# DLRM tower: embedding gathers, pairwise attention pooling and a three-layer MLP

A Trainium2 kernel in raw Bass, and a series of changes to it. Each change is traced through the code, then its result is given.

The kernel works through 1024 samples in eight tiles of 128; for each tile the Pool queue gathers 33 embedding rows per sample into `rows`, and PE transposes them so that ACT can copy them into `fields`. Each tile then takes 16 iterations of eight rows: the DVE writes pairwise products into `inner`, PE multiplies them by the attention weights into `main_psum`, ACT applies the relu into `fm`, and PE accumulates scores in `scores_psum`. While tile T runs, the softmax and the eight `final` steps of tile T - 1 and the gathers of tile T + 1 are interleaved with it, and the embeddings take a round trip through DRAM scratch to be laid out for the weighted sums in `side_psum`. After the last tile PE and ACT run the three-layer tower in `main_psum`. All order between engines comes from explicit semaphores with cumulative counts.

## The inputs

The reference program's inputs, by name, type and shape:

~~~text
r_gnn_feature: float32 [1024, 128]
ids: int32 [1024, 33]
tbl_0: float32 [1250, 128]
tbl_1: float32 [1000, 128]
tbl_2: float32 [125000, 128]
tbl_3: float32 [1250, 128]
tbl_4: float32 [1000, 128]
tbl_5: float32 [1250, 128]
tbl_6: float32 [1000, 128]
tbl_7: float32 [1000, 128]
tbl_8: float32 [12500, 128]
tbl_9: float32 [1000, 128]
tbl_10: float32 [1250, 128]
tbl_11: float32 [1000, 128]
tbl_12: float32 [1250, 128]
tbl_13: float32 [1250, 128]
tbl_14: float32 [1250, 128]
tbl_15: float32 [1000, 128]
tbl_16: float32 [1250, 128]
tbl_17: float32 [1250, 128]
tbl_18: float32 [12500, 128]
tbl_19: float32 [1000, 128]
tbl_20: float32 [1250, 128]
tbl_21: float32 [1000, 128]
tbl_22: float32 [1000, 128]
tbl_23: float32 [12500, 128]
tbl_24: float32 [1250, 128]
tbl_25: float32 [1250, 128]
tbl_26: float32 [12500, 128]
tbl_27: float32 [12500, 128]
tbl_28: float32 [1000, 128]
tbl_29: float32 [1000, 128]
tbl_30: float32 [1000, 128]
tbl_31: float32 [12500, 128]
tbl_32: float32 [12500, 128]
W_top1: float32 [384, 512]
b_top1: float32 [512]
W_top2: float32 [512, 256]
b_top2: float32 [256]
W_top3: float32 [256, 1]
L0_rec_attn_W: float32 [128, 128]
L0_rec_attn_b: float32 [128]
~~~

## The kernel

This version passes the check below.

~~~python
import concourse.bass as bass
from concourse import mybir
from contextlib import ExitStack
BATCH, FIELDS, DIM, GNN = 1024, 33, 128, 128
VOCAB = [1250, 1000, 125000, 1250, 1000, 1250, 1000, 1000, 12500, 1000, 1250, 1000, 1250, 1250, 1250, 1000, 1250,
         1250, 12500, 1000, 1250, 1000, 1000, 12500, 1250, 1250, 12500, 12500, 1000, 1000, 1000, 12500, 12500]
HIDDEN1, HIDDEN2 = 512, 256
def dlrm_tower_kernel(nc, gnn_t, ids, tables, w_top1, b_top1, w_top2, b_top2, w_top3, attn_w_t, attn_b, out):
    fp32, fp32r, int32, uint32 = mybir.dt.float32, mybir.dt.float32r, mybir.dt.int32, mybir.dt.uint32
    ALU, ACT, AX = mybir.AluOpType, mybir.ActivationFunctionType, mybir.AxisListType
    P = 128
    TILES = BATCH // P
    SHIFTS = (FIELDS - 1) // 2
    PAIRS = SHIFTS * FIELDS
    HALF = PAIRS // 2
    WRAPPED = FIELDS + SHIFTS
    GROUPS, QUADS = 4, P // 4
    ITERS = QUADS // 2
    ROWS = 2 * GROUPS
    UNITS = ROWS // 2
    FINAL = 16
    FSTEPS = P // FINAL
    CHUNK = FINAL // 2
    EVEN = FIELDS + 1
    PARTS = 3 * FIELDS
    TGROUPS = (FIELDS + 3) // 4
    SPLIT = UNITS - 1
    LOW_PART_STEPS = 3
    LOW_FIELDS = FIELDS // LOW_PART_STEPS
    STEP_SLOTS = 8
    U_WEIGHTS, U_FINAL, U_NEXT = 2, 3, 12
    U_LOOKUPS = 11
    GATHERS = FIELDS // U_LOOKUPS
    SPLIT = UNITS // 2
    FULL = UNITS - SPLIT
    LOW_PART_STEPS = 3
    LOW_FIELDS = FIELDS // LOW_PART_STEPS
    STEP_SLOTS = 6
    assert GATHERS * U_LOOKUPS == FIELDS and U_NEXT + 1 + LOW_PART_STEPS == ITERS and U_FINAL + FSTEPS < U_NEXT
    low_scratch = nc.dram_tensor("low_scratch", (BATCH, FIELDS, DIM), fp32).ap()
    raw_scratch = nc.dram_tensor("raw_scratch", (BATCH, FIELDS, DIM), fp32).ap()
    with ExitStack() as ctx:
        def sb(name, shape, dt=fp32):
            return ctx.enter_context(nc.sbuf_tensor(name, shape, dt))
        def sem(name):
            return ctx.enter_context(nc.semaphore(name))
        index = sb("index", [P, FIELDS], int32)
        rows = sb("rows", [P, FIELDS, DIM])
        low = sb("low", [P, 2, LOW_FIELDS, DIM])
        fields = sb("fields", [P, 2, P, WRAPPED])
        inner = sb("inner", [P, UNITS, 2, PAIRS])
        inner_high = sb("inner_high", [P, SPLIT, 2, PAIRS], fp32r)
        inner_low = sb("inner_low", [P, SPLIT, 2, PAIRS], fp32r)
        fm = sb("fm", [P, 2, GROUPS, PAIRS])
        gnn = sb("gnn", [P, BATCH])
        gnn_col = sb("gnn_col", [P, 2, GROUPS, QUADS])
        zeros = sb("zeros", [P, GROUPS])
        weights = sb("weights", [P, FIELDS * (WRAPPED + 1)])
        weight_parts = sb("weight_parts", [P, FIELDS, PARTS], fp32r)
        weights_t = sb("weights_t", [P, EVEN, P], fp32r)
        field_parts = sb("field_parts", [P, 2, CHUNK, DIM], fp32r)
        weighted = sb("weighted", [P, FINAL, FIELDS])
        attn_out = sb("attn_out", [P, BATCH])
        ident = sb("ident", [P, P])
        attn_w = sb("attn_w", [P, GNN])
        attn_w_high = sb("attn_w_high", [P, GNN], fp32r)
        attn_w_low = sb("attn_w_low", [P, GNN], fp32r)
        attn_bias = sb("attn_bias", [P, 1])
        w1 = sb("w1", [P, 3, HIDDEN1])
        w2 = sb("w2", [P, HIDDEN1 // P, HIDDEN2])
        w3 = sb("w3", [P, HIDDEN2 // P])
        b1 = sb("b1", [P, HIDDEN1 // P])
        b2 = sb("b2", [P, HIDDEN2 // P])
        neg_max = sb("neg_max", [P, 2])
        total = sb("total", [P, 2])
        result = sb("result", [1, BATCH])
        h1 = fields[:, :, :, :].rearrange("p a b f -> p (a b f)")[:, 0:4 * BATCH].rearrange("p (m b) -> p m b", m=4)
        h2 = rows[:, :, :].rearrange("p f d -> p (f d)")[:, 0:2 * BATCH].rearrange("p (m b) -> p m b", m=2)
        main_psum = ctx.enter_context(nc.psum_tensor("main_psum", [P, 2, 2, 512], fp32))
        scores_psum = ctx.enter_context(nc.psum_tensor("scores_psum", [P, 2, 512], fp32))
        side_psum = ctx.enter_context(nc.psum_tensor("side_psum", [P, 2, 512], fp32))
        index_loaded = sem("index_loaded")
        consts_loaded = sem("consts_loaded")
        tower_loaded = sem("tower_loaded")
        gathered = sem("gathered")
        raw_stored = sem("raw_stored")
        low_stored = [sem(f"low_stored{half}") for half in range(2)]
        LOW_STORES = (2 * 16, 16)
        parts_loaded = [sem(f"parts_loaded{c}") for c in range(2)]
        last_parts_loaded = [sem(f"last_parts_loaded{c}") for c in range(STEP_SLOTS)]
        stored = sem("stored")
        ident_zeroed = sem("ident_zeroed")
        ident_made = sem("ident_made")
        buffers_cleared = sem("buffers_cleared")
        full_ready = sem("full_ready")
        staged = sem("staged")
        high_made = sem("high_made")
        split_ready = sem("split_ready")
        attn_w_split = sem("attn_w_split")
        main_done = sem("main_done")
        relu_done = sem("relu_done")
        gnn_col_cleared = sem("gnn_col_cleared")
        gnn_col_ready = sem("gnn_col_ready")
        scored = sem("scored")
        max_ready = sem("max_ready")
        neg_max_ready = sem("neg_max_ready")
        exp_done = sem("exp_done")
        softmax_step = sem("softmax_step")
        parts_ready = sem("parts_ready")
        weights_filled = sem("weights_filled")
        weights_copied = sem("weights_copied")
        final_filled = sem("final_filled")
        final_multiplied = sem("final_multiplied")
        final_summed = sem("final_summed")
        ONE = 1
        fields_filled = sem("fields_filled")
        fields_copied = sem("fields_copied")
        fields_wrapped = sem("fields_wrapped")
        low_masked = sem("low_masked")
        low_made = sem("low_made")
        w1_summed = sem("w1_summed")
        layer_filled = sem("layer_filled")
        layer_copied = sem("layer_copied")
        waits_passed = sem("waits_passed")
        SOFTMAX_STEPS = 4
        TOWER_COLUMNS = [slice(0, BATCH // 2), slice(BATCH // 2, BATCH - P), slice(BATCH - P, BATCH)]
        TOWER_JOBS = [(cols, layer, m) for cols in TOWER_COLUMNS
                      for layer, outputs in enumerate((HIDDEN1 // P, HIDDEN2 // P, 1)) for m in range(outputs)]
        TOWER_LAST = len(TOWER_JOBS) * 2 // 3
        TOWER_EARLY = HIDDEN1 // P
        step_banks = (side_psum, scores_psum)
        def last_slot(slot):
            if slot < 2:
                return field_parts[:, slot, :, :]
            buffer, at = ((inner_high, slot - 2) if slot < 4 else (inner_low, slot - 4))
            flat = buffer[:, :, :, :].rearrange("p u r q -> p (u r q)")
            return flat[:, CHUNK * DIM * at:CHUNK * DIM * (at + 1)].rearrange("p (b d) -> p b d", d=DIM)
        def wait(eng, semaphore, value):
            if not isinstance(value, int) or value > 0:
                eng.wait_ge(semaphore, value)
        def wait_apart(eng, *waits):
            for semaphore, value in waits:
                eng.wait_ge(semaphore, value)
                eng.sem_inc(waits_passed, 1)
        block = ctx.enter_context(nc.Block())
        @block.sync
        def _(sp):
            def load_index(T):
                sp.dma_start(index[:, :], ids[bass.ts(T, P), :]).then_inc(index_loaded, 16)
            def load_parts(T):
                wait_apart(sp, (raw_stored, 16 * (T + 1)),
                           *((low_stored[half], LOW_STORES[half] * (T + 1)) for half in range(2)))
                with sp.Fori(0, FSTEPS) as k:
                    sp.wait_ge(final_filled, FSTEPS * T + k + ONE)
                    for c in range(2):
                        for part, source in enumerate((raw_scratch, low_scratch, raw_scratch)):
                            src = source[bass.ds(P * T + FINAL * k + CHUNK * c, CHUNK), :, :]
                            dst = field_parts[part * FIELDS:(part + 1) * FIELDS, c, :, :].bitcast(fp32)
                            sp.dma_start(dst, src.rearrange("b j d -> j b d")).then_inc(parts_loaded[c], 16)
            def store_rows(T):
                sp.wait_ge(gathered, 16 * FIELDS * (T + 1))
                sp.dma_start(raw_scratch[bass.ts(T, P), :, :], rows[:, :, :]).then_inc(raw_stored, 16)
                for third in range(LOW_PART_STEPS):
                    n = LOW_PART_STEPS * T + third
                    wait_apart(sp, (low_made, n + 1))
                    dst = low_scratch[bass.ts(T, P), LOW_FIELDS * third:LOW_FIELDS * (third + 1), :]
                    sp.dma_start(dst, low[:, third % 2, :, :]).then_inc(low_stored[third % 2], 16)
            def tile(T, has_prev, has_next):
                if has_next:
                    load_index(T + 1)
                if has_prev:
                    load_parts(T - 1)
                if has_next:
                    store_rows(T + 1)
            load_index(0)
            sp.dma_start(attn_w[:, :], attn_w_t).then_inc(consts_loaded, 16)
            sp.dma_start(attn_bias[:, :], attn_b).then_inc(consts_loaded, 16)
            sp.dma_start(gnn[:, :], gnn_t).then_inc(consts_loaded, 16)
            sp.dma_start(w1[:, :, :], w_top1.rearrange("(k p) n -> p k n", p=P)).then_inc(tower_loaded, 16)
            sp.dma_start(w2[:, :, :], w_top2.rearrange("(k p) n -> p k n", p=P)).then_inc(tower_loaded, 16)
            sp.dma_start(w3[:, :], w_top3).then_inc(tower_loaded, 16)
            sp.dma_start(b1[:, :], b_top1).then_inc(tower_loaded, 16)
            sp.dma_start(b2[:, :], b_top2).then_inc(tower_loaded, 16)
            store_rows(0)
            tile(0, False, True)
            with sp.Fori(1, TILES - 1) as T:
                tile(T, True, True)
            tile(TILES - 1, True, False)
            T = TILES - 1
            sp.wait_ge(raw_stored, 16 * TILES)
            for half in range(2):
                sp.wait_ge(low_stored[half], LOW_STORES[half] * TILES)
            sp.wait_ge(main_done, BATCH)
            sp.wait_ge(final_filled, FSTEPS * T + ONE)
            for chunk in range(2 * FSTEPS):
                slot = chunk % STEP_SLOTS
                if chunk >= STEP_SLOTS:
                    sp.wait_ge(final_filled, FSTEPS * T + (chunk - STEP_SLOTS) // 2 + 1 + ONE)
                for part, source in enumerate((raw_scratch, low_scratch, raw_scratch)):
                    src = source[P * T + CHUNK * chunk:P * T + CHUNK * (chunk + 1), :, :]
                    dst = last_slot(slot)[part * FIELDS:(part + 1) * FIELDS, :, :].bitcast(fp32)
                    sp.dma_start(dst, src.rearrange("b j d -> j b d")).then_inc(last_parts_loaded[slot], 16)
            sp.wait_ge(layer_copied, len(TOWER_JOBS))
            sp.dma_start(out.rearrange("b o -> o b"), result[:, :]).then_inc(stored, 16)
            sp.wait_ge(stored, 16)
        @block.gpsimd
        def _(pool):
            def gather(T, f):
                if f == 0:
                    wait(pool, index_loaded, 16 * (T + 1))
                    if not (isinstance(T, int) and T == 0):
                        wait_apart(pool, (fields_filled, TGROUPS * T), (raw_stored, 16 * T),
                                   (low_made, LOW_PART_STEPS * T))
                nc.gpsimd.indirect_dma_start(
                    out=rows[:, f, :], out_offset=None, in_=tables[f],
                    in_offset=bass.IndirectOffsetOnAxis(ap=index[:, f:f + 1], axis=0)).then_inc(gathered, 16)
            def set_column(T, u, s, first=False):
                t = 2 * u + s
                before = QUADS - 2 + s if first else t - 2
                if not first or not (isinstance(T, int) and T == 0):
                    wait_apart(pool, (scored, 2 * (ITERS * T + u) + s - 1))
                nc.gpsimd.tensor_copy(gnn_col[:, s, :, bass.ds(before, 1)].rearrange("p g o -> p (g o)"),
                                      zeros[:, :]).then_inc(gnn_col_cleared, 1)
                nc.gpsimd.tensor_copy(gnn_col[:, s, :, bass.ds(t, 1)].rearrange("p g o -> p (g o)"),
                                      gnn[:, bass.ts(T, P)].rearrange("p (g t) -> p g t", g=GROUPS)
                                      [:, :, bass.ds(t, 1)].rearrange("p g o -> p (g o)")).then_inc(gnn_col_ready, 1)
            def tile(T, has_next):
                for u in range(U_LOOKUPS):
                    for s in range(2):
                        set_column(T, u, s, u == 0)
                    if has_next:
                        for f in range(GATHERS * u, GATHERS * (u + 1)):
                            gather(T + 1, f)
                with pool.Fori(U_LOOKUPS, ITERS) as u:
                    for s in range(2):
                        set_column(T, u, s)
            for f in range(FIELDS):
                gather(0, f)
            nc.gpsimd.memset(ident[:, :], 0.0).then_inc(ident_zeroed, 1)
            nc.gpsimd.memset(zeros[:, :], 0.0)
            nc.gpsimd.memset(gnn_col[:, :, :, :], 0.0).then_inc(ident_zeroed, 1)
            pool.wait_ge(ident_zeroed, 2)
            nc.gpsimd.affine_select(out=ident[:, :], in_=ident[:, :], compare_op=ALU.not_equal, fill=1.0, base=0,
                                    pattern=[[-1, P]], channel_multiplier=1).then_inc(ident_made, 1)
            pool.wait_ge(consts_loaded, 48)
            tile(0, True)
            with pool.Fori(1, TILES - 1) as T:
                tile(T, True)
            tile(TILES - 1, False)
        @block.vector
        def _(dve):
            def wrap_fields(T):
                dve.wait_ge(fields_copied, TGROUPS * (T + 1))
                f = fields[:, bass.ds(T % 2, 1), :, :].rearrange("p o b f -> p (o b) f")
                nc.vector.tensor_copy(f[:, :, FIELDS:WRAPPED], f[:, :, 0:SHIFTS]).then_inc(fields_wrapped, 1)
                dve.wait_ge(fields_wrapped, T + 1)
            def product(T, u, n):
                t = 2 * u + n // 2
                it = ITERS * T + u
                if not (isinstance(it, int) and it == 0):
                    if n % 2 == 0:
                        dve.wait_ge(main_done, ROWS * (it - 1) + 2 * (n + 1))
                    else:
                        dve.wait_ge(split_ready, SPLIT * (it - 1) + n // 2 + 1)
                start = (T % 2) * (P * WRAPPED) + (GROUPS // 2 * (n % 2) * QUADS + t) * WRAPPED
                row = 2 * P * WRAPPED
                left = bass.AP(fields, start, [[row, P], [QUADS * WRAPPED, 2], [0, SHIFTS], [1, FIELDS]])
                right = bass.AP(fields, start + 1, [[row, P], [QUADS * WRAPPED, 2], [1, SHIFTS], [1, FIELDS]])
                nc.vector.tensor_tensor(inner[:, n, :, :].rearrange("p r (k i) -> p r k i", k=SHIFTS), left, right,
                                        ALU.mult).then_inc(staged if n % 2 else full_ready, 1)
            def remainder(T, u, n):
                it = ITERS * T + u
                dve.wait_ge(high_made, SPLIT * it + n // 2 + 1)
                nc.vector.tensor_tensor(inner_low[:, n // 2, :, :], inner[:, n, :, :],
                                        inner_high[:, n // 2, :, :].bitcast(fp32), ALU.subtract).then_inc(split_ready, 1)
            def iteration(T, u, after=None, between=(), first=None):
                steps = dict(enumerate(between))
                if first:
                    first()
                for n in range(UNITS):
                    if n % 2 == 0:
                        product(T, u, n)
                    else:
                        remainder(T, u, n)
                        if after:
                            product(*after, n)
                    if steps.get(n):
                        steps[n]()
            def make_low(T, third):
                n = LOW_PART_STEPS * T + third
                part = rows[:, LOW_FIELDS * third:LOW_FIELDS * (third + 1), :]
                to = low[:, third % 2, :, :]
                wait(dve, low_stored[third % 2], LOW_STORES[third % 2] * T + (16 if third == 2 else 0))
                nc.vector.tensor_scalar(to.bitcast(uint32), part.bitcast(uint32), 0xFFFFF000, None,
                                        ALU.bitwise_and).then_inc(low_masked, 1)
                dve.wait_ge(low_masked, n + 1)
                nc.vector.tensor_tensor(to, part, to, ALU.subtract).then_inc(low_made, 1)
            square = weights[:, 0:FIELDS * WRAPPED].rearrange("p (i j) -> p i j", j=WRAPPED)
            def softmax_max(T):
                dve.wait_ge(scored, QUADS * (T + 1))
                nc.vector.tensor_reduce(neg_max[:, 0:1], scores_psum[:, :, 0:HALF], AX.XY, ALU.max).then_inc(max_ready, 1)
                dve.wait_ge(max_ready, T + 1)
                nc.vector.tensor_scalar(neg_max[:, 1:2], neg_max[:, 0:1], -1.0, None, ALU.mult).then_inc(neg_max_ready, 1)
            def softmax_norm(T):
                dve.wait_ge(exp_done, T + 1)
                nc.vector.reciprocal(total[:, 1:2], total[:, 0:1]).then_inc(softmax_step, 1)
                dve.wait_ge(softmax_step, SOFTMAX_STEPS * T + 1)
                nc.vector.tensor_scalar(weights[:, 0:FIELDS * WRAPPED], weights[:, 0:FIELDS * WRAPPED], total[:, 1:2],
                                        100.0, ALU.mult, ALU.mult).then_inc(softmax_step, 1)
                dve.wait_ge(softmax_step, SOFTMAX_STEPS * T + 2)
                nc.vector.tensor_copy(square[:, SHIFTS + 1:FIELDS, 0:SHIFTS],
                                      square[:, SHIFTS + 1:FIELDS, FIELDS:WRAPPED]).then_inc(softmax_step, 1)
            def softmax_high(T):
                dve.wait_ge(softmax_step, SOFTMAX_STEPS * T + 3)
                nc.vector.tensor_copy(
                    weight_parts[:, :, 0:2 * FIELDS].rearrange("p i (c j) -> p i c j", c=2),
                    square[:, :, None, 0:FIELDS].to_broadcast([P, FIELDS, 2, FIELDS])).then_inc(softmax_step, 1)
            def softmax_low(T):
                dve.wait_ge(softmax_step, SOFTMAX_STEPS * T + 4)
                nc.vector.tensor_tensor(weight_parts[:, :, 2 * FIELDS:PARTS], square[:, :, 0:FIELDS],
                                        weight_parts[:, :, 0:FIELDS].bitcast(fp32), ALU.subtract).then_inc(parts_ready, 1)
            def final(T, k, banks=side_psum):
                step = FSTEPS * T + k
                dve.wait_ge(final_filled, step + 1 + ONE)
                dve.wait_ge(final_summed, step + ONE)
                f = fields[:, bass.ds(T % 2, 1), bass.ds(FINAL * k, FINAL), 0:FIELDS].rearrange(
                    "p o (c b) f -> p (o c) b f", c=2)
                nc.vector.tensor_tensor(
                    weighted[:, :, :].rearrange("p (c b) f -> p c b f", c=2),
                    banks[:, :, 0:CHUNK * EVEN].rearrange("p c (b f) -> p c b f", f=EVEN)[:, :, :, 0:FIELDS],
                    f, ALU.mult).then_inc(final_multiplied, 1)
                dve.wait_ge(final_multiplied, step + 1 + ONE)
                nc.vector.tensor_reduce(attn_out[:, bass.ds(P * T + FINAL * k, FINAL)], weighted[:, :, :], AX.X,
                                        ALU.add).then_inc(final_summed, 1)
            def tile(T, has_prev, has_next):
                iteration(T, 0, (T, 1))
                if has_prev:
                    iteration(T, 1, (T, 2), (lambda: softmax_max(T - 1), lambda: softmax_norm(T - 1),
                                             lambda: softmax_high(T - 1)))
                    iteration(T, 2, (T, 3), (lambda: softmax_low(T - 1),))
                else:
                    iteration(T, 1, (T, 2))
                    iteration(T, 2, (T, 3))
                iteration(T, U_FINAL, (T, U_FINAL + 1))
                iteration(T, U_FINAL + 1, (T, U_FINAL + 2))
                with dve.Fori(U_FINAL + 2, U_NEXT + 1) as u:
                    iteration(T, u, (T, u + 1), first=(lambda: final(T - 1, u - (U_FINAL + 2))) if has_prev else None)
                if has_prev:
                    wait_apart(dve, (weights_filled, TGROUPS * T))
                if has_next:
                    wait_apart(dve, (gathered, 16 * FIELDS * (T + 2)))
                for third in range(LOW_PART_STEPS):
                    u = U_NEXT + 1 + third
                    low_step = lambda: make_low(T + 1, third)
                    if u < ITERS - 1:
                        iteration(T, u, (T, u + 1), (low_step,) if has_next else ())
                    elif has_next:
                        iteration(T, u, (T + 1, 0), (lambda: wrap_fields(T + 1), None, low_step))
                    else:
                        iteration(T, u)
            dve.sem_inc(final_multiplied, ONE)
            dve.sem_inc(final_summed, ONE)
            nc.vector.memset(weights[:, :], 0.0)
            nc.vector.memset(weights_t[:, :, :].bitcast(fp32), 0.0).then_inc(buffers_cleared, 1)
            dve.wait_ge(consts_loaded, 48)
            nc.vector.tensor_copy(attn_w_high[:, :], attn_w[:, :]).then_inc(attn_w_split, 1)
            dve.wait_ge(attn_w_split, 1)
            nc.vector.tensor_tensor(attn_w_low[:, :], attn_w[:, :], attn_w_high[:, :].bitcast(fp32),
                                    ALU.subtract).then_inc(attn_w_split, 1)
            dve.wait_ge(tower_loaded, 80)
            nc.vector.tensor_tensor(w1[:, 0, :], w1[:, 0, :], w1[:, 2, :], ALU.add).then_inc(w1_summed, 1)
            dve.wait_ge(gathered, 16 * FIELDS)
            for third in range(LOW_PART_STEPS):
                make_low(0, third)
            wrap_fields(0)
            for n in (1, 3):
                product(0, 0, n)
            tile(0, False, True)
            with dve.Fori(1, TILES - 1) as T:
                tile(T, True, True)
            tile(TILES - 1, True, False)
            softmax_max(TILES - 1)
            softmax_norm(TILES - 1)
            softmax_high(TILES - 1)
            softmax_low(TILES - 1)
            for k in range(FSTEPS):
                final(TILES - 1, k, step_banks[k % 2])
        @block.scalar
        def _(act):
            def relu(T, u, b):
                n = P * T + ROWS * u + b
                s, g = b // GROUPS, b % GROUPS
                act.wait_ge(main_done, n + 1)
                if g == 0:
                    wait(act, scored, 2 * (ITERS * T + u) + s - 1)
                nc.scalar.activation(fm[:, s, g, :].rearrange("p (c h) -> p c h", c=2), main_psum[:, b % 2, :, 0:HALF],
                                     ACT.Relu, bias=attn_bias[:, 0:1]).then_inc(relu_done, 1)
            def exponentials(T):
                act.wait_ge(neg_max_ready, T + 1)
                at = weights[:, :].rearrange("p (i w) -> p w i", w=WRAPPED + 1)[:, 1:1 + SHIFTS, :]
                nc.scalar.activation(at.rearrange("p (c k) i -> p c k i", c=2),
                                     scores_psum[:, :, 0:HALF].rearrange("p c (k i) -> p c k i", i=FIELDS),
                                     ACT.Exp, bias=neg_max[:, 1:2], accum_out=total[:, 0:1]).then_inc(exp_done, 1)
            def copy_weights(T, m):
                n = min(4, FIELDS - 4 * m)
                act.wait_ge(weights_filled, TGROUPS * T + m + 1)
                nc.scalar.activation(weights_t[0:PARTS, 4 * m:4 * m + n, :],
                                     side_psum[0:PARTS, m % 2, 0:n * P].rearrange("p (i b) -> p i b", b=P),
                                     ACT.Copy).then_inc(weights_copied, 1)
            def copy_fields(T, m):
                n = min(4, FIELDS - 4 * m)
                act.wait_ge(fields_filled, TGROUPS * T + m + 1)
                f = fields[:, bass.ds(T % 2, 1), :, 4 * m:4 * m + n].rearrange("p o b f -> p f (o b)")
                nc.scalar.activation(f, side_psum[:, m % 2, 0:n * P].rearrange("p (f b) -> p f b", b=P),
                                     ACT.Copy).then_inc(fields_copied, 1)
            def high(T, u, n):
                it = ITERS * T + u
                act.wait_ge(staged, SPLIT * it + n // 2 + 1)
                if not (isinstance(it, int) and it == 0):
                    act.wait_ge(main_done, ROWS * (it - 1) + 2 * (n + 1))
                nc.scalar.activation(inner_high[:, n // 2, :, :], inner[:, n, :, :], ACT.Copy).then_inc(high_made, 1)
            def iteration(T, u, after=None, also=None):
                for b in range(ROWS):
                    relu(T, u, b)
                    if after and b % 4 == 3:
                        high(*after, b // 2)
                    if also:
                        also(b)
                if also:
                    also(ROWS)
            def tile(T, has_prev, has_next):
                def after_scores(b):
                    if b == GROUPS:
                        exponentials(T - 1)
                iteration(T, 0, (T, 1), after_scores if has_prev else None)
                iteration(T, 1, (T, 2))
                iteration(T, U_WEIGHTS, (T, U_WEIGHTS + 1), (lambda m: copy_weights(T - 1, m)) if has_prev else None)
                with act.Fori(U_FINAL, U_NEXT) as u:
                    iteration(T, u, (T, u + 1))
                if has_prev:
                    act.wait_ge(final_multiplied, FSTEPS * T + ONE)
                iteration(T, U_NEXT, (T, U_NEXT + 1), (lambda m: copy_fields(T + 1, m)) if has_next else None)
                with act.Fori(U_NEXT + 1, ITERS - 1) as u:
                    iteration(T, u, (T, u + 1))
                iteration(T, ITERS - 1, (T + 1, 0) if has_next else None)
            def tower(job):
                cols, layer, m = TOWER_JOBS[job]
                width = cols.stop - cols.start
                act.wait_ge(layer_filled, job + 1)
                if layer == 2:
                    nc.scalar.activation(result[0:1, cols], main_psum[0:1, job % 2, 0, 0:width],
                                         ACT.Copy).then_inc(layer_copied, 1)
                else:
                    to, bias = ((h1, b1), (h2, b2))[layer]
                    nc.scalar.activation(to[:, m, cols], main_psum[:, job % 2, 0, 0:width], ACT.Relu,
                                         bias=bias[:, m:m + 1]).then_inc(layer_copied, 1)
            for m in range(TGROUPS):
                copy_fields(0, m)
            act.wait_ge(consts_loaded, 48)
            act.wait_ge(buffers_cleared, 1)
            for n in (1, 3):
                high(0, 0, n)
            tile(0, False, True)
            with act.Fori(1, TILES - 1) as T:
                tile(T, True, True)
            tile(TILES - 1, True, False)
            exponentials(TILES - 1)
            act.wait_ge(tower_loaded, 80)
            for job in range(TOWER_EARLY):
                tower(job)
            for m in range(TGROUPS):
                copy_weights(TILES - 1, m)
            for job in range(TOWER_EARLY, len(TOWER_JOBS)):
                tower(job)
        @block.tensor
        def _(pe):
            def main(T, u, b):
                n = P * T + ROWS * u + b
                unit, row = b // 2, b % 2
                if row == 0:
                    it = ITERS * T + u
                    if unit % 2 == 0:
                        pe.wait_ge(full_ready, FULL * it + unit // 2 + 1)
                    else:
                        pe.wait_ge(split_ready, SPLIT * it + unit // 2 + 1)
                wait(pe, relu_done, n - 1)
                for c in range(2):
                    half = slice(c * HALF, (c + 1) * HALF)
                    if unit % 2 == 0:
                        passes = [(attn_w, inner[:, unit, row, half])]
                    else:
                        high, low_ = inner_high[:, unit // 2, row, half], inner_low[:, unit // 2, row, half]
                        passes = [(attn_w_high, high), (attn_w_low, high), (attn_w_high, low_)]
                    for i, (w, x) in enumerate(passes):
                        last = nc.tensor.matmul(main_psum[:, b % 2, c, 0:HALF], w[:, :], x, start=i == 0,
                                                stop=i == len(passes) - 1)
                last.then_inc(main_done, 1)
            def score(T, u, s, start=False, stop=False):
                q = 2 * (ITERS * T + u) + s
                pe.wait_ge(relu_done, GROUPS * (q + 1))
                pe.wait_ge(gnn_col_ready, q + 1)
                if start:
                    wait(pe, exp_done, T)
                for c in range(2):
                    for g in range(GROUPS):
                        last = nc.tensor.matmul(scores_psum[QUADS * g:QUADS * (g + 1), c, 0:HALF], gnn_col[:, s, g, :],
                                                fm[:, s, g, c * HALF:(c + 1) * HALF], start=start, stop=stop)
                last.then_inc(scored, 1)
            def transpose_weights(T, m):
                if m == 0:
                    pe.wait_ge(parts_ready, T + 1)
                    pe.wait_ge(fields_copied, TGROUPS * (TILES if isinstance(T, int) else T + 2))
                elif m >= 2:
                    pe.wait_ge(weights_copied, TGROUPS * T + m - 1)
                for i in range(4 * m, min(4 * m + 4, FIELDS)):
                    last = nc.tensor.transpose(side_psum[0:PARTS, m % 2, (i - 4 * m) * P:(i - 4 * m + 1) * P],
                                               weight_parts[:, i, :].bitcast(fp32), ident[:, :])
                last.then_inc(weights_filled, 1)
            def transpose_fields(T, m):
                if m == 0:
                    pe.wait_ge(gathered, 16 * FIELDS * (T + 1))
                    if not (isinstance(T, int) and T <= 1):
                        pe.wait_ge(final_multiplied, FSTEPS * (T - 1) + ONE)
                    else:
                        wait(pe, fields_copied, TGROUPS * T)
                elif m >= 2:
                    pe.wait_ge(fields_copied, TGROUPS * T + m - 1)
                for f in range(4 * m, min(4 * m + 4, FIELDS)):
                    last = nc.tensor.transpose(side_psum[:, m % 2, (f - 4 * m) * P:(f - 4 * m + 1) * P],
                                               rows[:, f, :], ident[:, :])
                last.then_inc(fields_filled, 1)
            def final(T, k, c):
                step = FSTEPS * T + k
                if c == 0:
                    pe.wait_ge(weights_copied, TGROUPS * (T + 1))
                    pe.wait_ge(final_multiplied, step + ONE)
                pe.wait_ge(parts_loaded[c], 48 * (step + 1))
                for b in range(CHUNK):
                    at = weights_t[0:PARTS, :, bass.ds(FINAL * k + CHUNK * c + b, 1)].rearrange("p i o -> p (i o)")
                    last = nc.tensor.matmul(side_psum[:, c, EVEN * b:EVEN * (b + 1)],
                                            field_parts[0:PARTS, c, b, :], at, start=True, stop=True)
                if c == 1:
                    last.then_inc(final_filled, 1)
            def last_final(k):
                step = FSTEPS * (TILES - 1) + k
                pe.wait_ge(final_multiplied, step - 1 + ONE)
                for c in range(2):
                    chunk = 2 * k + c
                    pe.wait_ge(last_parts_loaded[chunk % STEP_SLOTS], 48 * (chunk // STEP_SLOTS + 1))
                    for b in range(CHUNK):
                        last = nc.tensor.matmul(step_banks[k % 2][:, c, EVEN * b:EVEN * (b + 1)],
                                                last_slot(chunk % STEP_SLOTS)[0:PARTS, b, :],
                                                weights_t[0:PARTS, :, CHUNK * chunk + b], start=True, stop=True)
                last.then_inc(final_filled, 1)
            def iteration(T, u, before=None, also=None, step=None):
                for b in range(ROWS):
                    main(T, u, b)
                    if b == 1 and before:
                        score(*before, 1, stop=isinstance(u, int) and u == 0)
                    if b == GROUPS + 1:
                        score(T, u, 0, start=isinstance(u, int) and u == 0)
                    if also:
                        also(b)
                    if b % GROUPS == GROUPS - 1 and step is not None:
                        final(T - 1, step, b // GROUPS)
                if also:
                    also(ROWS)
            def tile(T, has_prev, has_next):
                iteration(T, 0, (T - 1, ITERS - 1) if has_prev else None)
                iteration(T, 1, (T, 0))
                iteration(T, U_WEIGHTS, (T, U_WEIGHTS - 1), (lambda m: transpose_weights(T - 1, m)) if has_prev else None)
                with pe.Fori(U_FINAL, U_FINAL + FSTEPS) as u:
                    iteration(T, u, (T, u - 1), step=u - U_FINAL if has_prev else None)
                for u in range(U_FINAL + FSTEPS, U_NEXT):
                    iteration(T, u, (T, u - 1))
                iteration(T, U_NEXT, (T, U_NEXT - 1), (lambda m: transpose_fields(T + 1, m)) if has_next else None)
                with pe.Fori(U_NEXT + 1, ITERS) as u:
                    iteration(T, u, (T, u - 1))
            pe.sem_inc(final_filled, ONE)
            pe.wait_ge(ident_made, 1)
            for m in range(TGROUPS):
                transpose_fields(0, m)
            pe.wait_ge(consts_loaded, 48)
            pe.wait_ge(attn_w_split, 2)
            tile(0, False, True)
            with pe.Fori(1, TILES - 1) as T:
                tile(T, True, True)
            tile(TILES - 1, True, False)
            score(TILES - 1, ITERS - 1, 1, stop=True)
            def tower(job):
                cols, layer, m = TOWER_JOBS[job]
                if layer == 0:
                    terms = [(w1[:, 0, m * P:(m + 1) * P], gnn[:, cols]), (w1[:, 1, m * P:(m + 1) * P], attn_out[:, cols])]
                elif layer == 1:
                    terms = [(w2[:, k, m * P:(m + 1) * P], h1[:, k, cols]) for k in range(HIDDEN1 // P)]
                else:
                    terms = [(w3[:, k:k + 1], h2[:, k, cols]) for k in range(HIDDEN2 // P)]
                if layer > 0 and m == 0:
                    pe.wait_ge(layer_copied, job)
                else:
                    wait(pe, layer_copied, job - 1)
                outputs = 1 if layer == 2 else P
                for i, (w, x) in enumerate(terms):
                    last = nc.tensor.matmul(main_psum[0:outputs, job % 2, 0, 0:cols.stop - cols.start], w, x,
                                            start=i == 0, stop=i == len(terms) - 1)
                last.then_inc(layer_filled, 1)
            pe.wait_ge(tower_loaded, 80)
            pe.wait_ge(w1_summed, 1)
            pe.wait_ge(relu_done, BATCH)
            pe.wait_ge(final_summed, FSTEPS * (TILES - 1) + ONE)
            for job in range(TOWER_EARLY):
                tower(job)
            for m in range(TGROUPS):
                transpose_weights(TILES - 1, m)
            pe.wait_ge(weights_copied, TGROUPS * TILES)
            job = TOWER_EARLY
            for k in range(FSTEPS):
                last_final(k)
                if job < TOWER_LAST:
                    tower(job)
                    job += 1
            for job in range(job, TOWER_LAST):
                tower(job)
            pe.wait_ge(final_summed, FSTEPS * TILES + ONE)
            for job in range(TOWER_LAST, len(TOWER_JOBS)):
                tower(job)
def kernel(**inputs):
    import numpy as np
    import concourse.bacc as bacc
    from concourse.bass_utils import run_bass_kernel_spmd
    nc = bacc.Bacc("TRN2", target_bir_lowering=False, num_devices=1)
    arrays = {}
    def dram(name, array):
        array = np.ascontiguousarray(array)
        arrays[name] = array
        return nc.dram_tensor(name, array.shape, mybir.dt.from_np(array.dtype), kind="ExternalInput").ap()
    def columns(vector):
        return np.asarray(vector).reshape(-1, 128).T
    out = nc.dram_tensor("out", (BATCH, 1), mybir.dt.float32, kind="ExternalOutput").ap()
    dlrm_tower_kernel(
        nc,
        gnn_t=dram("gnn_t", np.asarray(inputs["r_gnn_feature"]).T),
        ids=dram("ids", inputs["ids"]),
        tables=[dram(f"tbl_{f}", inputs[f"tbl_{f}"]) for f in range(FIELDS)],
        w_top1=dram("w_top1", inputs["W_top1"]),
        b_top1=dram("b_top1", columns(inputs["b_top1"])),
        w_top2=dram("w_top2", inputs["W_top2"]),
        b_top2=dram("b_top2", columns(inputs["b_top2"])),
        w_top3=dram("w_top3", columns(inputs["W_top3"])),
        attn_w_t=dram("attn_w_t", np.asarray(inputs["L0_rec_attn_W"]).T),
        attn_b=dram("attn_b", np.asarray(inputs["L0_rec_attn_b"]).reshape(-1, 1)),
        out=out)
    got = run_bass_kernel_spmd(nc, [arrays], core_ids=[0])
    return got.results[0]["out"]
~~~

## The check

Each version is built for the chip and then run in the instruction-level simulator with its race detector on. The run must end, and the outputs must be finite and agree with the reference within bounds. A version can fail by a data race (a PSUM bank conflict among them), a semaphore race, a deadlock, NaN or inf, wrong values, a read of memory that it has not written, or a refusal by the build. The simulator fills memory that was never written with NaN and refuses most reads of bytes that still belong to an earlier tile.

## Change 1, to the kernel above

~~~diff
--- before.py
+++ after.py
@@ -273,10 +273,8 @@
                 dve.wait_ge(high_made, SPLIT * it + n // 2 + 1)
                 nc.vector.tensor_tensor(inner_low[:, n // 2, :, :], inner[:, n, :, :],
                                         inner_high[:, n // 2, :, :].bitcast(fp32), ALU.subtract).then_inc(split_ready, 1)
-            def iteration(T, u, after=None, between=(), first=None):
+            def iteration(T, u, after=None, between=()):
                 steps = dict(enumerate(between))
-                if first:
-                    first()
                 for n in range(UNITS):
                     if n % 2 == 0:
                         product(T, u, n)
@@ -344,7 +342,7 @@
                 iteration(T, U_FINAL, (T, U_FINAL + 1))
                 iteration(T, U_FINAL + 1, (T, U_FINAL + 2))
                 with dve.Fori(U_FINAL + 2, U_NEXT + 1) as u:
-                    iteration(T, u, (T, u + 1), first=(lambda: final(T - 1, u - (U_FINAL + 2))) if has_prev else None)
+                    iteration(T, u, (T, u + 1), (lambda: final(T - 1, u - (U_FINAL + 2)),) if has_prev else ())
                 if has_prev:
                     wait_apart(dve, (weights_filled, TGROUPS * T))
                 if has_next:
@@ -487,7 +485,7 @@
                 for c in range(2):
                     half = slice(c * HALF, (c + 1) * HALF)
                     if unit % 2 == 0:
-                        passes = [(attn_w, inner[:, unit, row, half])]
+                        passes = [(attn_w, inner[:, 0, row, half])]
                     else:
                         high, low_ = inner_high[:, unit // 2, row, half], inner_low[:, unit // 2, row, half]
                         passes = [(attn_w_high, high), (attn_w_low, high), (attn_w_high, low_)]
~~~

The change moves the DVE's `final` from ahead of `product(T, u, 0)` to just after it, and makes `main` read `inner[:, 0, row, half]` for every even unit. Two things are to be checked: whether slot 0 of `inner` holds the even unit's own products whenever `main` reads it, and whether the waits of `product(T, u, 0)` can be met before PE needs the `final_multiplied` posted behind it.

`product` writes `inner[:, n, :, :]`, so unit 0 goes to slot 0 and unit 2 to slot 2, yet `main` now reads slot 0 for both. For unit 2 it waits for `full_ready` at `FULL * it + unit // 2 + 1`, which is 2 * it + 2, the post of `product(T, u, 2)`. The next writer of slot 0 is unit 0 of the following iteration. Its `main_done` wait covers only rows 0 and 1 of the iteration PE is in. In the first iteration the DVE may refill slot 0 after two rows, while PE's rows 4 and 5 still read it.

PE's step k + 1 runs in iteration k + 4 and, after row 3, waits for the `final_multiplied` of step k. The DVE issues that `final` in iteration k + 5, behind a product that needs rows 0 and 1 of iteration k + 4. Those rows precede the wait, so no circle closes.

Slot 0 also holds sample 2u where unit 2 needs 2u + 1. Those wrong sums would show only in the final outputs; the unordered write and read of `inner` come while PE is in iteration 0.

Verdict: it fails with a data race.

Result: the version failed with a data race.

~~~text
RaceCondition: Single-core race (core 0)
READ(inner) without proper synchronization with prior op WRITE(inner) which is DVE instruction #21, but this READ is only synchronized with DVE instructions through #18.
Prior Instruction I-1288 : DVE TensorTensor wait:S[main_done]>=2 out=[dt.float32@inner_set:[[4224, 128], [1, 1056]]] in=[dt.float32@fields_set+98:[[12544, 128], [1568, 2], [0, 16], [1, 33]], dt.float32@fields_set+99:[[12544, 128], [1568, 2], [1, 16], [1, 33]]] op=AluOpType.mult  update:S[full_ready]++1
Current Instruction I-3900 :  PE Matmult wait:S[relu_done]>=3 out=[dt.float32@main_psum_set:[[2048, 128], [1, 264]]] in=[dt.float32@inner_set:[[4224, 128], [1, 264]], dt.float32@attn_w_set:[[128, 128], [1, 128]]] start_tensor_calc=True stop_tensor_calc=True tile_size=(128, 128) tile_position=(0, 0) 
~~~

## Change 2, to the kernel above

~~~diff
--- before.py
+++ after.py
@@ -348,7 +348,7 @@
                 if has_prev:
                     wait_apart(dve, (weights_filled, TGROUPS * T))
                 if has_next:
-                    wait_apart(dve, (gathered, 16 * FIELDS * (T + 2)))
+                    wait_apart(dve, (gathered, 16 * FIELDS * (T + 1)))
                 for third in range(LOW_PART_STEPS):
                     u = U_NEXT + 1 + third
                     low_step = lambda: make_low(T + 1, third)
~~~

The change lowers by one tile's gathers the `gathered` count that the DVE waits for before its `make_low(T + 1, third)` steps. Two things are to be checked: whether every gather of tile T + 1 has landed in `rows` before `make_low(T + 1, 0)` reads it, and whether the `main_done` wait of `product(T, U_NEXT + 1, 0)` passes only after PE's `gathered` wait in `transpose_fields(T + 1, 0)`.

Each gather posts 16, so tile T + 1's 33 gathers bring `gathered` to 528 * (T + 2). The DVE's own wait now stops at 528 * (T + 1), which covers the tiles up to T only. `make_low(T + 1, 0)` is step 0 of iteration 13, so it is queued on the DVE behind `product(T, 13, 0)`. The other two thirds follow in iterations 14 and 15.

That product waits for `main_done` at `ROWS * (it - 1) + 2 * (n + 1)`, which is 8 * (16T + 12) + 2, the post of row 1 of iteration 12. In that iteration PE issues row 0, then `also(0)`, which is `transpose_fields(T + 1, 0)` with `pe.wait_ge(gathered, 16 * FIELDS * (T + 1))` for its own argument, hence 528 * (T + 2), and only then row 1. The Trainium skill's page "TensorE: Matmul & The Clock Gate" states that matmuls start and complete in program order, so the count proves that the wait has passed.

Later gathers cannot fill it: tile T + 2's wait for `low_made` at 3 * (T + 2). Every read of `rows` in `make_low(T + 1, third)` is ordered through PE.

Verdict: it passes the check.

Result: the version passed the check.

## Change 3, on top of change 2

This one passes the check and is taken as given; later changes start from it.

~~~diff
--- before.py
+++ after.py
@@ -83,6 +83,7 @@
         consts_loaded = sem("consts_loaded")
         tower_loaded = sem("tower_loaded")
         gathered = sem("gathered")
+        first_gathered = [sem(f"first_gathered{third}") for third in range(LOW_PART_STEPS)]
         raw_stored = sem("raw_stored")
         low_stored = [sem(f"low_stored{half}") for half in range(2)]
         LOW_STORES = (2 * 16, 16)
@@ -158,7 +159,11 @@
                             dst = field_parts[part * FIELDS:(part + 1) * FIELDS, c, :, :].bitcast(fp32)
                             sp.dma_start(dst, src.rearrange("b j d -> j b d")).then_inc(parts_loaded[c], 16)
             def store_rows(T):
-                sp.wait_ge(gathered, 16 * FIELDS * (T + 1))
+                if isinstance(T, int) and T == 0:
+                    for landed in first_gathered:
+                        sp.wait_ge(landed, 16 * LOW_FIELDS)
+                else:
+                    sp.wait_ge(gathered, 16 * FIELDS * T)
                 sp.dma_start(raw_scratch[bass.ts(T, P), :, :], rows[:, :, :]).then_inc(raw_stored, 16)
                 for third in range(LOW_PART_STEPS):
                     n = LOW_PART_STEPS * T + third
@@ -213,7 +218,8 @@
                                    (low_made, LOW_PART_STEPS * T))
                 nc.gpsimd.indirect_dma_start(
                     out=rows[:, f, :], out_offset=None, in_=tables[f],
-                    in_offset=bass.IndirectOffsetOnAxis(ap=index[:, f:f + 1], axis=0)).then_inc(gathered, 16)
+                    in_offset=bass.IndirectOffsetOnAxis(ap=index[:, f:f + 1], axis=0)).then_inc(
+                        first_gathered[f // LOW_FIELDS] if isinstance(T, int) and T == 0 else gathered, 16)
             def set_column(T, u, s, first=False):
                 t = 2 * u + s
                 before = QUADS - 2 + s if first else t - 2
@@ -369,12 +375,13 @@
                                     ALU.subtract).then_inc(attn_w_split, 1)
             dve.wait_ge(tower_loaded, 80)
             nc.vector.tensor_tensor(w1[:, 0, :], w1[:, 0, :], w1[:, 2, :], ALU.add).then_inc(w1_summed, 1)
-            dve.wait_ge(gathered, 16 * FIELDS)
             for third in range(LOW_PART_STEPS):
+                dve.wait_ge(first_gathered[third], 16 * LOW_FIELDS)
+                if third == LOW_PART_STEPS - 1:
+                    wrap_fields(0)
+                    for n in (1, 3):
+                        product(0, 0, n)
                 make_low(0, third)
-            wrap_fields(0)
-            for n in (1, 3):
-                product(0, 0, n)
             tile(0, False, True)
             with dve.Fori(1, TILES - 1) as T:
                 tile(T, True, True)
@@ -518,7 +525,8 @@
                 last.then_inc(weights_filled, 1)
             def transpose_fields(T, m):
                 if m == 0:
-                    pe.wait_ge(gathered, 16 * FIELDS * (T + 1))
+                    if not (isinstance(T, int) and T == 0):
+                        pe.wait_ge(gathered, 16 * FIELDS * T)
                     if not (isinstance(T, int) and T <= 1):
                         pe.wait_ge(final_multiplied, FSTEPS * (T - 1) + ONE)
                     else:
@@ -526,6 +534,8 @@
                 elif m >= 2:
                     pe.wait_ge(fields_copied, TGROUPS * T + m - 1)
                 for f in range(4 * m, min(4 * m + 4, FIELDS)):
+                    if isinstance(T, int) and T == 0 and f % LOW_FIELDS == 0:
+                        pe.wait_ge(first_gathered[f // LOW_FIELDS], 16 * LOW_FIELDS)
                     last = nc.tensor.transpose(side_psum[:, m % 2, (f - 4 * m) * P:(f - 4 * m + 1) * P],
                                                rows[:, f, :], ident[:, :])
                 last.then_inc(fields_filled, 1)
~~~

## Change 4, on top of change 3

~~~diff
--- before.py
+++ after.py
@@ -195,7 +195,7 @@
             sp.wait_ge(raw_stored, 16 * TILES)
             for half in range(2):
                 sp.wait_ge(low_stored[half], LOW_STORES[half] * TILES)
-            sp.wait_ge(main_done, BATCH)
+            sp.wait_ge(main_done, 2 * BATCH)
             sp.wait_ge(final_filled, FSTEPS * T + ONE)
             for chunk in range(2 * FSTEPS):
                 slot = chunk % STEP_SLOTS
@@ -265,7 +265,7 @@
                 it = ITERS * T + u
                 if not (isinstance(it, int) and it == 0):
                     if n % 2 == 0:
-                        dve.wait_ge(main_done, ROWS * (it - 1) + 2 * (n + 1))
+                        dve.wait_ge(main_done, 2 * (ROWS * (it - 1) + 2 * (n + 1)))
                     else:
                         dve.wait_ge(split_ready, SPLIT * (it - 1) + n // 2 + 1)
                 start = (T % 2) * (P * WRAPPED) + (GROUPS // 2 * (n % 2) * QUADS + t) * WRAPPED
@@ -397,11 +397,12 @@
             def relu(T, u, b):
                 n = P * T + ROWS * u + b
                 s, g = b // GROUPS, b % GROUPS
-                act.wait_ge(main_done, n + 1)
                 if g == 0:
                     wait(act, scored, 2 * (ITERS * T + u) + s - 1)
-                nc.scalar.activation(fm[:, s, g, :].rearrange("p (c h) -> p c h", c=2), main_psum[:, b % 2, :, 0:HALF],
-                                     ACT.Relu, bias=attn_bias[:, 0:1]).then_inc(relu_done, 1)
+                for c in range(2):
+                    act.wait_ge(main_done, 2 * n + c + 1)
+                    nc.scalar.activation(fm[:, s, g, c * HALF:(c + 1) * HALF], main_psum[:, b % 2, c, 0:HALF],
+                                         ACT.Relu, bias=attn_bias[:, 0:1]).then_inc(relu_done, 1)
             def exponentials(T):
                 act.wait_ge(neg_max_ready, T + 1)
                 at = weights[:, :].rearrange("p (i w) -> p w i", w=WRAPPED + 1)[:, 1:1 + SHIFTS, :]
@@ -424,7 +425,7 @@
                 it = ITERS * T + u
                 act.wait_ge(staged, SPLIT * it + n // 2 + 1)
                 if not (isinstance(it, int) and it == 0):
-                    act.wait_ge(main_done, ROWS * (it - 1) + 2 * (n + 1))
+                    act.wait_ge(main_done, 2 * (ROWS * (it - 1) + 2 * (n + 1)))
                 nc.scalar.activation(inner_high[:, n // 2, :, :], inner[:, n, :, :], ACT.Copy).then_inc(high_made, 1)
             def iteration(T, u, after=None, also=None):
                 for b in range(ROWS):
@@ -490,8 +491,8 @@
                         pe.wait_ge(full_ready, FULL * it + unit // 2 + 1)
                     else:
                         pe.wait_ge(split_ready, SPLIT * it + unit // 2 + 1)
-                wait(pe, relu_done, n - 1)
                 for c in range(2):
+                    wait(pe, relu_done, 2 * (n - 2) + c + 1)
                     half = slice(c * HALF, (c + 1) * HALF)
                     if unit % 2 == 0:
                         passes = [(attn_w, inner[:, unit, row, half])]
@@ -501,10 +502,10 @@
                     for i, (w, x) in enumerate(passes):
                         last = nc.tensor.matmul(main_psum[:, b % 2, c, 0:HALF], w[:, :], x, start=i == 0,
                                                 stop=i == len(passes) - 1)
-                last.then_inc(main_done, 1)
+                    last.then_inc(main_done, 1)
             def score(T, u, s, start=False, stop=False):
                 q = 2 * (ITERS * T + u) + s
-                pe.wait_ge(relu_done, GROUPS * (q + 1))
+                pe.wait_ge(relu_done, 2 * GROUPS * (q + 1))
                 pe.wait_ge(gnn_col_ready, q + 1)
                 if start:
                     wait(pe, exp_done, T)
@@ -616,7 +617,7 @@
                 last.then_inc(layer_filled, 1)
             pe.wait_ge(tower_loaded, 80)
             pe.wait_ge(w1_summed, 1)
-            pe.wait_ge(relu_done, BATCH)
+            pe.wait_ge(relu_done, 2 * BATCH)
             pe.wait_ge(final_summed, FSTEPS * (TILES - 1) + ONE)
             for job in range(TOWER_EARLY):
                 tower(job)
~~~

The change splits each `relu` into two half-row activations, posts `main_done` and `relu_done` once per half, and rescales the waits on them. Two things are to be checked: whether `wait(pe, relu_done, 2 * (n - 2) + c + 1)` ensures the half of `main_psum` about to be overwritten has been read, and whether every other wait on `main_done` or `relu_done` counts halves.

`main_psum` is `[P, 2, 2, 512]` in fp32, so each pair (`b % 2`, `c`) is a 2 KiB bank of its own. Row n writes the bank that row n - 2 used, since eight rows per iteration keep the parity across iterations. ACT posts `relu_done` once per half in queue order, so half c of row n - 2 is post 2 * (n - 2) + c + 1, exactly the awaited value. For rows 0 and 1 it is at most 0, `wait` emits nothing, and the banks are fresh. ACT reads half c behind `main_done` at 2 * n + c + 1, that half's own post from PE.

The other `main_done` waits are in `product` and `high`, both doubled to 2 * (8 * (it - 1) + 2 * (n + 1)), through the second half of the unit's last row, and SP's `2 * BATCH`, all 2048 halves, ahead of reusing `inner_high` and `inner_low`. The other `relu_done` waits are `score` with `2 * GROUPS * (q + 1)`, eight halves per group of four rows, and the tower's `2 * BATCH`. Each half of `fm` is also written behind the `scored` wait of its group of four rows. No count of whole rows is left.

Verdict: it passes the check.

Result: the version passed the check.

## Change 5, on top of change 3

~~~diff
--- before.py
+++ after.py
@@ -30,6 +30,7 @@
     STEP_SLOTS = 8
     U_WEIGHTS, U_FINAL, U_NEXT = 2, 3, 12
     U_LOOKUPS = 11
+    FINAL_AFTER = (5, 7)
     GATHERS = FIELDS // U_LOOKUPS
     SPLIT = UNITS // 2
     FULL = UNITS - SPLIT
@@ -195,7 +196,7 @@
             sp.wait_ge(raw_stored, 16 * TILES)
             for half in range(2):
                 sp.wait_ge(low_stored[half], LOW_STORES[half] * TILES)
-            sp.wait_ge(main_done, BATCH)
+            sp.wait_ge(main_done, 2 * BATCH)
             sp.wait_ge(final_filled, FSTEPS * T + ONE)
             for chunk in range(2 * FSTEPS):
                 slot = chunk % STEP_SLOTS
@@ -265,7 +266,7 @@
                 it = ITERS * T + u
                 if not (isinstance(it, int) and it == 0):
                     if n % 2 == 0:
-                        dve.wait_ge(main_done, ROWS * (it - 1) + 2 * (n + 1))
+                        dve.wait_ge(main_done, 2 * (ROWS * (it - 1) + 2 * (n + 1)))
                     else:
                         dve.wait_ge(split_ready, SPLIT * (it - 1) + n // 2 + 1)
                 start = (T % 2) * (P * WRAPPED) + (GROUPS // 2 * (n % 2) * QUADS + t) * WRAPPED
@@ -397,11 +398,12 @@
             def relu(T, u, b):
                 n = P * T + ROWS * u + b
                 s, g = b // GROUPS, b % GROUPS
-                act.wait_ge(main_done, n + 1)
                 if g == 0:
                     wait(act, scored, 2 * (ITERS * T + u) + s - 1)
-                nc.scalar.activation(fm[:, s, g, :].rearrange("p (c h) -> p c h", c=2), main_psum[:, b % 2, :, 0:HALF],
-                                     ACT.Relu, bias=attn_bias[:, 0:1]).then_inc(relu_done, 1)
+                for c in range(2):
+                    act.wait_ge(main_done, 2 * n + c + 1)
+                    nc.scalar.activation(fm[:, s, g, c * HALF:(c + 1) * HALF], main_psum[:, b % 2, c, 0:HALF],
+                                         ACT.Relu, bias=attn_bias[:, 0:1]).then_inc(relu_done, 1)
             def exponentials(T):
                 act.wait_ge(neg_max_ready, T + 1)
                 at = weights[:, :].rearrange("p (i w) -> p w i", w=WRAPPED + 1)[:, 1:1 + SHIFTS, :]
@@ -424,7 +426,7 @@
                 it = ITERS * T + u
                 act.wait_ge(staged, SPLIT * it + n // 2 + 1)
                 if not (isinstance(it, int) and it == 0):
-                    act.wait_ge(main_done, ROWS * (it - 1) + 2 * (n + 1))
+                    act.wait_ge(main_done, 2 * (ROWS * (it - 1) + 2 * (n + 1)))
                 nc.scalar.activation(inner_high[:, n // 2, :, :], inner[:, n, :, :], ACT.Copy).then_inc(high_made, 1)
             def iteration(T, u, after=None, also=None):
                 for b in range(ROWS):
@@ -490,8 +492,8 @@
                         pe.wait_ge(full_ready, FULL * it + unit // 2 + 1)
                     else:
                         pe.wait_ge(split_ready, SPLIT * it + unit // 2 + 1)
-                wait(pe, relu_done, n - 1)
                 for c in range(2):
+                    wait(pe, relu_done, 2 * (n - 2) + c + 1)
                     half = slice(c * HALF, (c + 1) * HALF)
                     if unit % 2 == 0:
                         passes = [(attn_w, inner[:, unit, row, half])]
@@ -501,10 +503,10 @@
                     for i, (w, x) in enumerate(passes):
                         last = nc.tensor.matmul(main_psum[:, b % 2, c, 0:HALF], w[:, :], x, start=i == 0,
                                                 stop=i == len(passes) - 1)
-                last.then_inc(main_done, 1)
+                    last.then_inc(main_done, 1)
             def score(T, u, s, start=False, stop=False):
                 q = 2 * (ITERS * T + u) + s
-                pe.wait_ge(relu_done, GROUPS * (q + 1))
+                pe.wait_ge(relu_done, 2 * GROUPS * (q + 1))
                 pe.wait_ge(gnn_col_ready, q + 1)
                 if start:
                     wait(pe, exp_done, T)
@@ -571,8 +573,8 @@
                         score(T, u, 0, start=isinstance(u, int) and u == 0)
                     if also:
                         also(b)
-                    if b % GROUPS == GROUPS - 1 and step is not None:
-                        final(T - 1, step, b // GROUPS)
+                    if b in FINAL_AFTER and step is not None:
+                        final(T - 1, step, FINAL_AFTER.index(b))
                 if also:
                     also(ROWS)
             def tile(T, has_prev, has_next):
@@ -616,7 +618,7 @@
                 last.then_inc(layer_filled, 1)
             pe.wait_ge(tower_loaded, 80)
             pe.wait_ge(w1_summed, 1)
-            pe.wait_ge(relu_done, BATCH)
+            pe.wait_ge(relu_done, 2 * BATCH)
             pe.wait_ge(final_summed, FSTEPS * (TILES - 1) + ONE)
             for job in range(TOWER_EARLY):
                 tower(job)
~~~

The change posts `main_done` and `relu_done` once per half row, rescales their waits, and moves PE's chunk 0 of `final` from after row 3 to after row 5. Two things are to be checked: whether each `main_done` and `relu_done` threshold covers the halves read or overwritten behind it, and whether the `final_multiplied` wait after row 5 can be met by DVE work that does not need PE's later rows.

Each row now yields two posts on `main_done` and two on `relu_done`. An even `product` overwrites `inner[:, n]` behind 2 * (8 * (it - 1) + 2 * (n + 1)), which includes both halves of row 2n + 1, the slot's last reader; `high` uses the same value for `inner_high`. ACT reads half c of row n at 2 * n + c + 1. PE rewrites that bank in row n + 2, whose `relu_done` wait is 2 * n + c + 1, the post of its read. `score` asks for eight halves per four rows, and SP and the tower ask for all 2048.

PE's chunk 0 of step k follows row 5 of iteration k + 3 and waits for the `final_multiplied` of step k - 1. For k > 0 the DVE issues that multiply at the head of iteration k + 4; for k = 0 the count was posted before tile T. Ahead of it lies DVE iteration k + 3, whose waits reach back to `main_done` rows of iteration k + 2 and to `high` posts that ACT makes during its iteration k + 2. The multiply itself needs `final_filled`, posted after row 7 of iteration k + 2. Nothing there needs PE's rows 6 and 7 of iteration k + 3, so the wait is met, and chunk 1 follows row 7 in order.

Verdict: it passes the check.

Result: the version passed the check.
